# A change to a kernel

A Trainium2 kernel in raw Bass. Each change is traced through the code before it is run; then its result is given, and at the end why.

## The inputs

From the reference program:

~~~python
kernel_name = 'mk_flamingo_gated_d2_seqx_r8_1d5e99'
~~~

The reference program's inputs, by name, type and shape:

~~~text
x: float32 [64, 64, 128]
ctx_1024: float32 [64, 64, 128]
mask_BxS2_bk0: bool [64, 64]
g_xattn: float32 [2]
g_ffn: float32 [2]
L0_xattn_ln_x_g: float32 [128]
L0_xattn_ln_x_b: float32 [128]
L0_xattn_ln_l_g: float32 [128]
L0_xattn_ln_l_b: float32 [128]
L0_xattn_q_gamma: float32 [64]
L0_xattn_k_gamma: float32 [64]
L0_xattn_W_q: float32 [128, 128]
L0_xattn_W_kv: float32 [128, 256]
L0_xattn_W_out: float32 [128, 128]
L0_xattn_b_out: float32 [128]
L0_ffn_norm_g: float32 [128]
L0_ffn_norm_b: float32 [128]
L0_ffn_slot_g: float32 [128]
L0_ffn_slot_b: float32 [128]
L0_ffn_scale: float32 [1]
L0_ffn_slot_embeds: float32 [16, 64, 128]
L0_ffn_Wg: float32 [16, 128, 256]
L0_ffn_bg: float32 [16, 256]
L0_ffn_Wu: float32 [16, 128, 256]
L0_ffn_bu: float32 [16, 256]
L0_ffn_Wd: float32 [16, 256, 128]
L0_ffn_bd: float32 [16, 128]
L1_xattn_gamma_media: float32 [128]
L1_xattn_beta_media: float32 [128]
L1_xattn_gamma_lat: float32 [128]
L1_xattn_beta_lat: float32 [128]
L1_xattn_Wq: float32 [128, 1024]
L1_xattn_bq: float32 [1024]
L1_xattn_Wkv: float32 [128, 2048]
L1_xattn_bkv: float32 [2048]
L1_xattn_Wo: float32 [1024, 128]
L1_xattn_bo: float32 [128]
L1_ffn_router_w: float32 [8, 128]
L1_ffn_w_gate: float32 [8, 256, 128]
L1_ffn_w_up: float32 [8, 256, 128]
L1_ffn_w_down: float32 [8, 128, 256]
~~~

## The kernel

This version passes the check below. Parts that the changes do not touch are left out, as marked.

~~~python
from contextlib import ExitStack
import concourse.bass as bass
from concourse import mybir
F32 = mybir.dt.float32
F32R = mybir.dt.float32r
U8 = mybir.dt.uint8
U32 = mybir.dt.uint32
ALU = mybir.AluOpType
ACT = mybir.ActivationFunctionType
AX = mybir.AxisListType
P = 128
BATCHES = 64
SEQ = 64
D = 128
PAIRS = BATCHES // 2
OB = 8
OP = OB // 2
OT = OB * SEQ
OCTETS = BATCHES // OB
EPS = 1e-5
RMS_EPS = 1e-8
MASKED = -1e30
def need(eng, sem, count):
    if isinstance(count, int) and count <= 0:
        return
    eng.wait_ge(sem, count)
def walk(eng, body):
    body(-1, 1)
    body(0, 0)
    if OCTETS > 2:
        with eng.Fori(0, (OCTETS - 2) // 2) as turn:
            body(turn * 2 + 1, 1)
            body(turn * 2 + 2, 0)
    body(OCTETS - 1, 1)
def has_core(o):
    return not (isinstance(o, int) and o < 0)
def has_head(o):
    return not (isinstance(o, int) and o >= OCTETS - 1)
def column(vector):
    return vector.rearrange("(d a) -> d a", a=1)
def all_rows(vector):
    return vector.partition_broadcast(P)
def over(ap, n, at):
    ap = ap.unsqueeze(at)
    shape = list(ap.shape)
    shape[at] = n
    return ap.to_broadcast(shape)
class Chip:
    def __init__(self, nc, ins, out, keep):
        self.nc, self.ins, self.out, self.keep = nc, ins, out, keep
        sb = self.sb(keep)
        self.x = sb("x", [P, PAIRS, D])
        self.bn = sb("x_bn", [P, PAIRS, 6])
        self.stats = sb("x_stats", [P, PAIRS, 2])
        self.inv = sb("x_inv", [P, PAIRS])
        self.cstats = sb("ctx_stats", [P, PAIRS, 2])
        self.cinv = sb("ctx_inv", [P, PAIRS])
        self.ident = sb("ident", [P, P])
        self.gates = sb("gates", [P, 4])
        self.stored = keep.enter_context(nc.semaphore("out_stored"))
    def sb(self, ctx):
        def make(name, shape, dt=F32):
            return ctx.enter_context(self.nc.sbuf_tensor(name, shape, dt))
        return make
    def bank(self, ctx, name, shape=None, banks=1):
        shape = shape or [P, 512 * banks]
        return ctx.enter_context(self.nc.psum_tensor(name, shape, F32))
    def sem(self, ctx):
        sems = []
        def clear():
            self.nc.clear_and_free_semaphores(sems)
            self.nc.all_engine_barrier()
        def make(name):
            sems.append(self.nc.alloc_semaphore(name=name))
            return sems[-1]
        ctx.callback(clear)
        return make
def product3(pe, out, stationary, moving, start=True, stop=True, **more):
    pe.matmul(out, stationary[0], moving[0], start=start, stop=False, **more)
    pe.matmul(out, stationary[0], moving[1], start=False, stop=False, **more)
    return pe.matmul(out, stationary[1], moving[0], start=False, stop=stop, **more)
def tokens(ap):
    return ap.rearrange("(p b) n d -> (b n) p d", b=2)
# ... lines 84 to 92 left out
        def _(sp):
            for q in range(4):
                s = slice(q * PAIRS // 4, (q + 1) * PAIRS // 4)
                sp.dma_start(c.x[:, s, :], tokens(ins["x"])[:, s, :]).then_inc(loaded[q], 16)
            for g in range(4):
                src = ins["g_ffn" if g % 2 else "g_xattn"][g // 2:g // 2 + 1]
                sp.dma_start(graw[:, g:g + 1], src.partition_broadcast(P)).then_inc(gate_loaded, 16)
        @block.gpsimd
        def _(pool):
            pool.memset(c.ident[:], 0.0).then_inc(zeroed, 1)
            pool.wait_ge(zeroed, 1)
            pool.affine_select(out=c.ident[:], in_=c.ident[:], compare_op=ALU.not_equal, fill=1.0, base=0,
                               pattern=[[-1, P]], channel_multiplier=1)
        @block.scalar
        def _(act):
            act.wait_ge(gate_loaded, 64)
            act.activation(c.gates[:], graw[:], ACT.Tanh)
        @block.vector
        def _(dve):
            for t in range(PAIRS):
                if t % (PAIRS // 4) == 0:
                    dve.wait_ge(loaded[t // (PAIRS // 4)], 16)
                dve.bn_stats(c.bn[:, t, :], c.x[:, t, :])
def stage_attention0(c):
    nc, ins = c.nc, c.ins
    HEADS, DH = 2, 64
    with ExitStack() as ctx:
# ... lines 120 to 133 left out
        xh, ch = sb("x_hat0", [P, OP, D]), sb("ctx_hat0", [P, OP, D])
# ... lines 135 to 150 left out
        X, K = c.bank(ctx, "psX", [P, OB, P], 2), c.bank(ctx, "psK", [P, OB // 2, 2 * D], 2)
        S, T = c.bank(ctx, "psS", [P, OB, P], 2), c.bank(ctx, "psT", [P, OB, P], 2)
# ... lines 153 to 159 left out
        def half_of(g):
            return slice(g * OB // 2, (g + 1) * OB // 2)
# ... lines 162 to 179 left out
        def _(pool):
# ... lines 181 to 193 left out
            def body(o, par):
                if has_core(o):
                    for g in range(2):
                        need(pool, s["row_inv"], 2 * o + g + 1)
                        r = half_of(g)
                        pool.tensor_tensor(pr[:, r, :], pr[:, r, :], over(rs[:, r], P, 2), ALU.mult
                                           ).then_inc(s["probs_normed"], 1)
                if has_core(o):
                    need(pool, s["x_hat"], o + 1)
                    xo = c.x[:, bass.ds(4 * o, OP), :]
                    pool.tensor_tensor(xo, xo, over(gbout[:], OP, 1), ALU.add).then_inc(s["x_biased"], 1)
            walk(pool, body)
        @block.vector
        def _(dve):
# ... lines 208 to 220 left out
            dve.wait_ge(s["inv_done"], 2)
            def finish(o):
                need(dve, s["out_proj"], o + 1)
                need(dve, s["x_biased"], o + 1)
                xo = c.x[:, bass.ds(4 * o, OP), :]
                dve.scalar_tensor_tensor(fresh[:], T[:, 0:OP, :], c.gates[:, 0:1], xo, ALU.mult, ALU.add
                                         ).then_inc(s["x_new"], 1)
                keep_fresh(c, dve, o, fresh, bn, s["x_new"], s["bn"])
            def body(o, par):
# ... lines 230 to 244 left out
                if has_core(o):
                    need(dve, s["pt"], o)
                    for g in range(2):
                        r = half_of(g)
                        need(dve, s["sim"], 2 * o + g + 1)
                        dve.tensor_reduce(nmax[:, r], S[:, r, :], AX.X, ALU.max, negate=True).then_inc(s["neg_max"], 1)
                        need(dve, s["neg_max"], 2 * o + g + 1)
                        dve.tensor_tensor(pr[:, r, :], S[:, r, :], over(nmax[:, r], P, 2), ALU.add
                                          ).then_inc(s["shifted"], 1)
                    for g in range(2):
                        r = half_of(g)
                        need(dve, s["exped"], 2 * o + g + 1)
                        dve.tensor_reduce(rs[:, r], pr[:, r, :], AX.X, ALU.add).then_inc(s["row_sum"], 1)
                        need(dve, s["row_sum"], 2 * o + g + 1)
                        dve.reciprocal(rs[:, r], rs[:, r]).then_inc(s["row_inv"], 1)
                if has_head(o):
# ... lines 261 to 273 left out
                    need(dve, s["root"], h + 1)
                    dve.tensor_scalar(root[:], root[:], RMS_EPS, None, ALU.max).then_inc(s["root_max"], 1)
                    need(dve, s["root_max"], h + 1)
                    dve.reciprocal(root[:], root[:]).then_inc(s["root_inv"], 1)
# ... lines 278 to 284 left out
                    dve.tensor_tensor(qn[:].rearrange("p b (h d) -> p (b h) d", h=HEADS),
                                      q[:].rearrange("p b (h d) -> p (b h) d", h=HEADS),
                                      over(root[:, 16:24], DH, 2), ALU.mult).then_inc(s["qn"], 1)
            walk(dve, body)
            finish(OCTETS - 1)
        @block.scalar
        def _(act):
# ... lines 292 to 297 left out
            def body(o, par):
# ... lines 299 to 337 left out
                if has_core(o):
                    need(act, s["av"], o + 1)
                    need(act, s["out_proj"], o)
                    act.copy(oT[0:DH, :, :], S[0:DH, :, 0:SEQ])
                    act.copy(oT[DH:P, :, :], S[DH:P, :, SEQ:P]).then_inc(s["oT_ready"], 1)
                if has_head(o):
                    need(act, s["kt"], h + 1)
# ... lines 345 to 426 left out
def stage_experts0(c):
    nc, ins = c.nc, c.ins
    E, F = 16, 2 * P
    CH = E // 2
    EH = 2 * E
    LAST = CH * OCTETS - 1
    with ExitStack() as ctx:
# ... lines 434 to 436 left out
        wd = sb("w_down", [P, E, 2, D])
        seT = [sb(f"slotsT_{n}", [P, E * SEQ], F32R) for n in ("hi", "lo")]
        bd = sb("b_down", [P, CH, D])
        bcol = sb("b_cols", [P, 2, EH])
# ... lines 441 to 446 left out
        lnT = [[sb(f"x_normedT_{n}{i}", [P, OT], F32R) for n in ("hi", "lo")] for i in range(2)]
        ca = [sb(f"combine{i}", [P, OP, E * SEQ]) for i in range(2)]
        na, ra = sb("neg_max_c", [P, OP]), [sb(f"combine_inv{i}", [P, OP]) for i in range(2)]
        eb = [sb(f"dispatchT{i}", [P, OB, SEQ]) for i in range(2)]
        nm, rb = sb("neg_max_d", [P, OB]), sb("dispatch_inv", [P, OB])
        dn = sb("dispatch", [P, OP, P])
        ct = [sb(f"combineT{i}", [P, OP, P]) for i in range(2)]
        sl = [[sb(f"slots_{n}{i}", [P, 2, OB, SEQ], F32R) for n in ("hi", "lo")] for i in range(2)]
        gel = [sb(f"gelu{i}", [P, OT]) for i in range(2)]
        hid = [sb(f"hidden{i}", [P, 2, OT]) for i in range(2)]
        eo = [sb(f"expert_out{i}", [P, OP, D]) for i in range(2)]
        fresh, bn = sb("x_fresh1", [P, OP, D]), sb("bn_b", [P, OP, 6])
        G = [c.bank(ctx, f"psG{i}") for i in range(2)]
        U = [c.bank(ctx, f"psU{i}") for i in range(2)]
        OUT, DN = c.bank(ctx, "psOut", [P, OP, D]), c.bank(ctx, "psDown", [P, OP, D])
        M = c.bank(ctx, "psM", [P, 2, 512], 2)
        M0 = M[:, 0, :]
        M1 = M[:, 1, :].rearrange("p (t s) -> p t s", t=OP)
        names = ("wg_loaded wu_loaded wd_loaded slots_loaded vecs_loaded rows_loaded split_hi split_lo "
                 "aggr inv_a inv_b inv_done slot_bn slot_aggr slot_gb slot_hat slot_tx slot_T slot_hi slot_lo b_t b_ready "
                 "x_hat x_scaled x_normed tx lnT_hi lnT_lo la la_max la_exp la_inv la_gated lb lb_max lb_shifted lb_exp "
                 "lb_sum lb_inv eb_normed td d_ready ct_t ct_ready sl sl_hi sl_lo gate up gelu hidden down eo_ready "
                 "combined x_new bn")
        s = {n: sem("b_" + n) for n in names.split()}
# ... lines 471 to 478 left out
        wu_raw = ca[1][:].rearrange("p t n -> p (t n)").rearrange("p (e f) -> p e f", e=E)
        def exists(o, ch, ahead):
            return not isinstance(o, int) or 0 <= CH * o + ch + ahead <= LAST
        @block.sync
        def _(sp):
# ... lines 484 to 496 left out
            for e in range(2):
                sp.dma_start(bd[e * SEQ:(e + 1) * SEQ, :, :],
                             ins["L0_ffn_bd"].rearrange("(c e) d -> e c d", e=2)[e].partition_broadcast(SEQ)
                             ).then_inc(s["wd_loaded"], 16)
        @block.gpsimd
        def _(pool):
# ... lines 503 to 505 left out
            def body(o, par):
                for ch in range(CH):
                    k = o * CH + ch
                    if ch == 0 and has_head(o):
# ... lines 510 to 512 left out
                        t = xn[1 - par]
                        pool.tensor_tensor(t[:], xh[:], over(ng[:], OP, 1), ALU.mult).then_inc(s["x_scaled"], 1)
                        need(pool, s["x_scaled"], o + 2)
                        pool.tensor_tensor(t[:], t[:], over(nb[:], OP, 1), ALU.add).then_inc(s["x_normed"], 1)
                    if exists(o, ch, 2):
                        need(pool, s["lb_inv"], k + 3)
                        e = eb[ch % 2]
                        pool.tensor_tensor(e[:], e[:], over(rb[:], SEQ, 2), ALU.mult).then_inc(s["eb_normed"], 1)
            walk(pool, body)
        @block.vector
        def _(dve):
# ... lines 524 to 530 left out
            dve.wait_ge(s["slot_aggr"], CH)
            norm_scales(dve, work, [(c.stats, True), (sst, False)], s["inv_a"])
            dve.wait_ge(s["inv_b"], 2)
            dve.reciprocal(c.inv[:], work[:, 0, 0:PAIRS]).then_inc(s["inv_done"], 1)
# ... lines 535 to 548 left out
            dve.wait_ge(s["wd_loaded"], 48)
            def hidden(k, e, ch, half):
                q = 4 * k + 2 * e + half
                need(dve, s["up"], q + 1)
                need(dve, s["gelu"], q + 1)
                need(dve, s["down"], 2 * k)
                dve.scalar_tensor_tensor(hid[e][:, half, :], U[half][:], bcol[:, 1, 4 * ch + 2 * e + half:][:, 0:1],
                                         gel[half][:], ALU.add, ALU.mult).then_inc(s["hidden"], 1)
            def expert_out(k, g, ch):
                need(dve, s["down"], 2 * k + g + 1)
                need(dve, s["combined"], 2 * k + g - 1)
                dve.tensor_tensor(eo[g][:], DN[:], over(bd[:, ch, :], OP, 1), ALU.add
                                  ).then_inc(s["eo_ready"], 1)
            def finish(o, par):
                need(dve, s["combined"], 2 * CH * (o + 1))
                need(dve, s["x_normed"], o + 1)
                for p in range(OP):
                    last = dve.scalar_tensor_tensor(fresh[:, p, :], OUT[:, p, :], ra[par][:, p:p + 1],
                                                    c.x[:, 4 * o + p, :], ALU.mult, ALU.add)
                last.then_inc(s["x_new"], 1)
                keep_fresh(c, dve, o, fresh, bn, s["x_new"], s["bn"])
            def body(o, par):
                for ch in range(CH):
                    k = o * CH + ch
                    if has_core(o):
                        hidden(k, 0, ch, 0)
                        if exists(o, ch, -1):
                            expert_out(k - 1, 1, (ch - 1) % CH)
                    if exists(o, ch, 2):
                        e = eb[ch % 2]
                        need(dve, s["lb"], k + 3)
                        scores = M0.rearrange("p (b n) -> p b n", b=OB)
                        dve.tensor_reduce(nm[:], scores, AX.X, ALU.max, negate=True).then_inc(s["lb_max"], 1)
                        need(dve, s["lb_max"], k + 3)
                        need(dve, s["td"], k + 1)
                        dve.tensor_tensor(e[:], scores, over(nm[:], SEQ, 2), ALU.add).then_inc(s["lb_shifted"], 1)
                    if has_core(o):
                        hidden(k, 0, ch, 1)
                        if ch == 0 and not (isinstance(o, int) and o == 0):
                            finish(o - 1, 1 - par)
                    if ch == 0 and has_head(o):
                        need(dve, s["x_normed"], o + 1)
                        for p in range(OP):
                            t = 4 * (o + 1) + p
                            last = dve.tensor_scalar(xh[:, p, :], c.x[:, t, :], c.stats[:, t, 0:1],
                                                     c.inv[:, bass.ds(t, 1)], ALU.subtract, ALU.mult)
                        last.then_inc(s["x_hat"], 1)
                    if has_core(o):
                        hidden(k, 1, ch, 0)
                        hidden(k, 1, ch, 1)
                    if exists(o, ch, 1):
                        i = (ch + 1) % 2
                        need(dve, s["sl_hi"], k + 2)
                        need(dve, s["up"], 4 * k)
                        for b in range(2):
                            hi, lo = (sl[i][n][:].rearrange("p e (t b) n -> p e t b n", b=2)[:, :, :, b, :] for n in (0, 1))
                            last = dve.tensor_tensor(
                                lo, M[:, b, :].rearrange("p (t e n) -> p e t n", t=OP, e=2), hi.bitcast(F32), ALU.subtract)
                        last.then_inc(s["sl_lo"], 1)
                    if has_core(o):
                        expert_out(k, 0, ch)
                    if ch == 1 and has_head(o):
                        need(dve, s["lnT_hi"], o + 2)
                        need(dve, s["la"], 4 * o)
                        need(dve, s["lb"], 8 * o)
                        t = lnT[1 - par]
                        dve.tensor_tensor(t[1][:], M0, t[0][:].bitcast(F32), ALU.subtract).then_inc(s["lnT_lo"], 1)
                    if 2 <= ch < 2 + OP and has_head(o):
                        p = ch - 2
                        need(dve, s["la"], 4 * (o + 1) + p + 1)
                        need(dve, s["la_exp"], 4 * (o + 1) + p)
                        dve.tensor_reduce(na[:, p:p + 1], M[:].rearrange("p a n -> p (a n)"), AX.X, ALU.max, negate=True
                                          ).then_inc(s["la_max"], 1)
                        if p == OP - 1:
                            need(dve, s["la_exp"], 4 * (o + 2))
                            r = ra[1 - par]
                            dve.reciprocal(r[:], r[:]).then_inc(s["la_inv"], 1)
                            need(dve, s["la_inv"], o + 2)
                            dve.tensor_scalar(r[:], r[:], c.gates[:, 1:2], None, ALU.mult).then_inc(s["la_gated"], 1)
                    if exists(o, ch, 2):
                        e = eb[ch % 2]
                        need(dve, s["lb_exp"], k + 3)
                        need(dve, s["eb_normed"], k + 2)
                        dve.tensor_reduce(rb[:], e[:], AX.X, ALU.add).then_inc(s["lb_sum"], 1)
                        need(dve, s["lb_sum"], k + 3)
                        dve.reciprocal(rb[:], rb[:]).then_inc(s["lb_inv"], 1)
            walk(dve, body)
            expert_out(LAST, 1, CH - 1)
            finish(OCTETS - 1, 1)
        @block.scalar
        def _(act):
            for n, wide in enumerate((PAIRS, CH)):
                act.wait_ge(s["inv_a"], n + 1)
                act.activation(work[:, n, 0:wide], work[:, n, 0:wide], ACT.Sqrt).then_inc(s["inv_b"], 1)
            act.wait_ge(s["slot_gb"], 1)
            act.wait_ge(s["slot_tx"], 1)
            act.activation(se_T, M[:].rearrange("p a n -> p (a n)"), ACT.Identity, bias=slot_gb[:, 1:2],
                           scale=slot_gb[:, 0:1]).then_inc(s["slot_T"], 1)
            act.wait_ge(s["slot_T"], 1)
            act.copy(seT[0][:], se_T).then_inc(s["slot_hi"], 1)
            act.wait_ge(s["wg_loaded"], 16)
            act.copy(wg[0][:], wg_raw).then_inc(s["split_hi"], 1)
            act.wait_ge(s["wu_loaded"], 16)
            act.copy(wu[0][:], wu_raw).then_inc(s["split_hi"], 1)
            act.wait_ge(s["b_ready"], 1)
            act.wait_ge(s["split_lo"], 2)
            def gelu(k, e, ch, half):
                q = 4 * k + 2 * e + half
                need(act, s["gate"], q + 1)
                need(act, s["hidden"], q - 1)
                act.activation(gel[half][:], G[half][:], ACT.Gelu, bias=bcol[:, 0, 4 * ch + 2 * e + half:][:, 0:1]
                               ).then_inc(s["gelu"], 1)
            def body(o, par):
                for ch in range(CH):
                    k = o * CH + ch
                    i = (ch + 1) % 2
                    if has_core(o):
                        gelu(k, 0, ch, 0)
                        gelu(k, 0, ch, 1)
                    if exists(o, ch, 1):
                        need(act, s["td"], k + 2)
                        need(act, s["sl"], k + 1)
                        act.copy(dn[:], M1).then_inc(s["d_ready"], 1)
                    if has_core(o):
                        gelu(k, 1, ch, 0)
                    if exists(o, ch, 1):
                        need(act, s["ct_t"], k + 2)
                        need(act, s["combined"], 2 * k)
                        act.copy(ct[i][:], M1).then_inc(s["ct_ready"], 1)
                    if has_core(o):
                        gelu(k, 1, ch, 1)
                    if exists(o, ch, 1):
                        need(act, s["sl"], k + 2)
                        need(act, s["up"], 4 * k)
                        need(act, s["sl_lo"], k)
                        for b in range(2):
                            hi = sl[i][0][:].rearrange("p e (t b) n -> p e t b n", b=2)[:, :, :, b, :]
                            last = act.copy(hi, M[:, b, :].rearrange("p (t e n) -> p e t n", t=OP, e=2))
                        last.then_inc(s["sl_hi"], 1)
                    if ch == 1 and has_head(o):
                        need(act, s["tx"], o + 2)
                        need(act, s["la"], 4 * o)
                        need(act, s["lb"], 8 * o)
                        act.copy(lnT[1 - par][0][:], M0).then_inc(s["lnT_hi"], 1)
                    if exists(o, ch, 2):
                        need(act, s["lb_shifted"], k + 3)
                        act.activation(eb[ch % 2][:], eb[ch % 2][:], ACT.Exp).then_inc(s["lb_exp"], 1)
                    if 2 <= ch < 2 + OP and has_head(o):
                        p = ch - 2
                        need(act, s["la_max"], 4 * (o + 1) + p + 1)
                        need(act, s["ct_t"], 8 * o)
                        need(act, s["x_new"], o)
                        act.activation(ca[1 - par][:, p, :], M[:].rearrange("p a n -> p (a n)"), ACT.Exp,
                                       bias=na[:, p:p + 1], accum_out=ra[1 - par][:, p:p + 1]).then_inc(s["la_exp"], 1)
            walk(act, body)
        @block.tensor
        def _(pe):
# ... lines 706 to 716 left out
            pe.wait_ge(s["wd_loaded"], 48)
            def gate_up(k, e, ch, half):
                q = 4 * k + 2 * e + half
                need(pe, s["sl_hi"], k + 1)
                need(pe, s["sl_lo"], k + 1)
                x = [sl[ch % 2][n][:, e, :, :].rearrange("p b n -> p (b n)") for n in (0, 1)]
                cols = slice(half * P, (half + 1) * P)
                need(pe, s["gelu"], q - 1)
                product3(pe, G[half][:], [w[:, 2 * ch + e, cols] for w in wg], x).then_inc(s["gate"], 1)
                need(pe, s["hidden"], q - 1)
                product3(pe, U[half][:], [w[:, 2 * ch + e, cols] for w in wu], x).then_inc(s["up"], 1)
            def down(k, g, ch):
                need(pe, s["eo_ready"], 2 * k + g)
                for half in range(2):
                    need(pe, s["hidden"], 4 * k + 3 + half)
                    for j in range(OP):
                        b = OP * g + j
                        for e in range(2):
                            last = pe.matmul(DN[e * SEQ:(e + 1) * SEQ, j, :], hid[e][:, half, b * SEQ:(b + 1) * SEQ],
                                             wd[:, 2 * ch + e, half, :], start=(half == 0 and j == 0), stop=(half == 1),
                                             skip_group_check=True)
                last.then_inc(s["down"], 1)
            def combine(k, g, ch, o=None):
                need(pe, s["eo_ready"], 2 * k + g + 1)
                if g == 0:
                    need(pe, s["ct_ready"], k + 1)
                first = ch == 0 and g == 0
                if first:
                    need(pe, s["x_new"], o)
                for j in range(OP):
                    t, r = 2 * g + j // 2, slice(j % 2 * SEQ, (j % 2 + 1) * SEQ)
                    last = pe.matmul(OUT[r, t, :], ct[ch % 2][:, t, r], eo[g][:, j, :], start=first and j < 2,
                                     stop=(ch == CH - 1), skip_group_check=True)
                last.then_inc(s["combined"], 1)
            def body(o, par):
                for ch in range(CH):
                    k = o * CH + ch
                    i = (ch + 1) % 2
                    if has_core(o):
                        gate_up(k, 0, ch, 0)
                        if exists(o, ch, -1):
                            down(k - 1, 1, (ch - 1) % CH)
                            combine(k - 1, 0, (ch - 1) % CH, o)
                    if exists(o, ch, 2):
                        need(pe, s["sl_hi"], k + 1)
                        need(pe, s["sl_lo"], k + 1)
                        if ch == 2 and has_head(o):
                            need(pe, s["lnT_hi"], o + 2)
                            need(pe, s["lnT_lo"], o + 2)
                        if 3 <= ch <= 6 and has_head(o):
                            need(pe, s["la_exp"], 4 * (o + 1) + ch - 2)
                        need(pe, s["lb_shifted"], k + 2)
                        c2 = (ch + 2) % CH
                        ln = lnT[par if ch < CH - 2 else 1 - par]
                        product3(pe, M0, [w[:, c2 * P:(c2 + 1) * P] for w in seT], [w[:] for w in ln]
                                 ).then_inc(s["lb"], 1)
                    if has_core(o):
                        gate_up(k, 0, ch, 1)
                    if exists(o, ch, 1):
                        need(pe, s["eb_normed"], k + 2)
                        need(pe, s["sl_hi"], k + 1)
                        need(pe, s["sl_lo"], k + 1)
                        e = eb[i][:].rearrange("p (t b) n -> p t (b n)", b=2)
                        for t in range(OP):
                            last = pe.transpose(M1[:, t, :], e[:, t, :], c.ident[:])
                        last.then_inc(s["td"], 1)
                    if has_core(o):
                        if exists(o, ch, -1):
                            combine(k - 1, 1, (ch - 1) % CH)
                        gate_up(k, 1, ch, 0)
                    if exists(o, ch, 1):
                        need(pe, s["d_ready"], k + 2)
                        src = ca[par if ch < CH - 1 else 1 - par]
                        c1 = (ch + 1) % CH
                        if c1 == 0:
                            need(pe, s["la_exp"], 4 * (o + 2))
                        for t in range(OP):
                            last = pe.transpose(M1[:, t, :], src[:, t, c1 * P:(c1 + 1) * P], c.ident[:])
                        last.then_inc(s["ct_t"], 1)
                    if has_core(o):
                        gate_up(k, 1, ch, 1)
                    if exists(o, ch, 1):
                        need(pe, s["ct_ready"], k + 2)
                        if exists(o, ch, 2):
                            need(pe, s["lb_shifted"], k + 3)
                        src = xn[par if ch < CH - 1 else 1 - par]
                        for b in range(OB):
                            r = slice((b % 2) * SEQ, (b % 2 + 1) * SEQ)
                            last = pe.matmul(M[:, b % 2, (b // 2) * P:(b // 2 + 1) * P], src[r, b // 2, :],
                                             dn[r, b // 2, :], start=True, stop=True)
                        last.then_inc(s["sl"], 1)
                    if has_core(o):
                        down(k, 0, ch)
                    if ch == 1 and has_head(o):
                        need(pe, s["x_normed"], o + 2)
                        need(pe, s["sl_hi"], k + 2)
                        need(pe, s["sl_lo"], k + 2)
                        for t in range(OP):
                            last = pe.transpose(M[:, 0, t * P:(t + 1) * P], xn[1 - par][:, t, :], c.ident[:])
                        last.then_inc(s["tx"], 1)
                    if 2 <= ch < 2 + OP and has_head(o):
                        p = ch - 2
                        need(pe, s["sl_hi"], k + 2)
                        need(pe, s["sl_lo"], k + 2)
                        need(pe, s["lnT_hi"], o + 2)
                        need(pe, s["lnT_lo"], o + 2)
                        need(pe, s["la_exp"], 4 * (o + 1) + p)
                        for half in range(2):
                            last = product3(pe, M[:, half, :], [w[:, p * P:(p + 1) * P] for w in lnT[1 - par]],
                                            [w[:, half * 512:(half + 1) * 512] for w in seT])
                        last.then_inc(s["la"], 1)
            walk(pe, body)
            down(LAST, 1, CH - 1)
            combine(LAST, 0, CH - 1)
            combine(LAST, 1, CH - 1)
def stage_attention1(c):
    nc, ins = c.nc, c.ins
    H = 8
    HP = H // 2
    SCALE = float(D) ** -0.5
    with ExitStack() as ctx:
        sb, sem = c.sb(ctx), c.sem(ctx)
        ctx_sb = sb("ctx1", [P, PAIRS, D])
        work = sb("inv_work2", [P, 1, PAIRS])
        wq, wkv, wo = sb("w_q1", [P, H, D]), sb("w_kv1", [P, 2 * H, D]), sb("w_o1", [P, H, D])
        wT = [sb(f"w_{n}T1", [P, H, D]) for n in "qkv"]
        a = [sb(f"A_{n}", [P, H, D], F32R) for n in ("hi", "lo")]
        a_raw = sb("A_raw", [P, H, D])
        bh = sb("B", [P, H, D])
        b_rows = sb("b_rows1", [H, 2, D])
        b_cols = sb("b_cols1", [P, 2, H])
        bv_all = sb("bv_all", [P, H, P])
        cq = sb("cq", [P, H])
        bo, gbo = sb("b_o1", [P, D]), sb("gated_b_o1", [P, D])
        cols = sb("norm_cols1", [P, 4])
        xh, ch = sb("x_hat2", [P, OP, D]), sb("ctx_hat2", [P, OP, D])
        kvT = [sb(f"kv_inT{i}", [P, OB, P]) for i in range(2)]
        kvN = [sb(f"kv_in2_{i}", [P, OB, D]) for i in range(2)]
        lat = [sb(f"latents_{n}", [P, OB, SEQ], F32R) for n in ("hi", "lo")]
        qT = [sb(f"qAT{i}", [P, OB, H, SEQ]) for i in range(2)]
        pr = [sb(f"probs1_{i}", [P, HP, P]) for i in range(4)]
        nmax, rs = [sb(f"neg_max1_{i}", [P, HP]) for i in range(2)], sb("row_sum1", [P, HP])
# ... lines 859 to 861 left out
        S = [c.bank(ctx, f"psS{i}", [P, HP, P]) for i in range(2)]
        X = c.bank(ctx, "psX2", [P, OB, P], 2)
        Q, T = c.bank(ctx, "psQ"), c.bank(ctx, "psT2", [P, HP, P])
        Y, O = c.bank(ctx, "psY"), c.bank(ctx, "psO2")
        WX = [(X[:, 0:HP, :], X[:, HP:H, :]), (S[0][:], S[1][:]), (T[:], Q[:].rearrange("p (h d) -> p h d", h=HP))]
        names = ("w_loaded o_loaded cols_loaded rows_loaded aggr inv_a inv_b inv_done wt wT_ready bt "
                 "b_ready bv_ready a_prod a_raw a_hi a_lo cq_prod cq_ready b_prod bh_ready bo_prod bo_ready gbo_ready "
                 "x_hat ctx_hat tx kvT lat_hi lat_lo kn kvN q q_ready scores neg_max shifted exped row_sum row_inv normed "
                 "tp probsT av yT out x_biased x_new bn x_kept")
        s = {n: sem("c_" + n) for n in names.split()}
        ctx_loaded = [sem(f"c_ctx_loaded{n}") for n in range(4)]
        block = ctx.enter_context(nc.Block())
        def exists(o, j, back):
            return not isinstance(o, int) or 0 <= OB * o + j - back < BATCHES
        def q_bank(o, h):
            return Y if not has_core(o) and h % 2 else Q
        def parity(par, j, back):
            return par if j >= back else 1 - par
        def slots(eng, slot):
            def body(o, par):
                for j in range(OB):
                    slot(o, par, j)
            walk(eng, body)
            for j in range(6):
                slot(OCTETS, 0, j)
# ... lines 887 to 901 left out
        def _(pool):
            pool.wait_ge(s["b_ready"], 1)
            pool.tensor_copy(bv_all[:], over(b_cols[:, 1, :], P, 2)).then_inc(s["bv_ready"], 1)
            pool.wait_ge(s["bo_ready"], 1)
            pool.tensor_scalar(gbo[:], bo[:], c.gates[:, 2:3], None, ALU.mult).then_inc(s["gbo_ready"], 1)
            pool.wait_ge(s["gbo_ready"], 1)
            def slot(o, par, j):
                n = o * OB + j
                if exists(o, j, 1):
                    need(pool, s["row_inv"], n)
                    p = pr[(j - 1) % 4]
                    pool.tensor_tensor(p[:], p[:], over(rs[:], P, 2), ALU.mult).then_inc(s["normed"], 1)
                if j == 0 and has_head(o):
                    need(pool, s["x_hat"], o + 2)
                    xo = c.x[:, bass.ds(4 * (o + 1), OP), :]
                    pool.tensor_tensor(xo, xo, over(gbo[:], OP, 1), ALU.add).then_inc(s["x_biased"], 1)
                if j == 1 and has_head(o):
                    need(pool, s["kvT"], 2 * (o + 2))
                    need(pool, s["lat_hi"], o + 2)
                    need(pool, s["q"], 8 * (o + 1))
                    pool.tensor_tensor(lat[1][:], kvT[1 - par][:, :, SEQ:P], lat[0][:].bitcast(F32), ALU.subtract
                                       ).then_inc(s["lat_lo"], 1)
            slots(pool, slot)
        @block.vector
        def _(dve):
            x_stats(c, dve, s["aggr"])
            norm_scales(dve, work, [(c.stats, True)], s["inv_a"])
            dve.wait_ge(s["inv_b"], 1)
            dve.reciprocal(c.inv[:], work[:, 0, :]).then_inc(s["inv_done"], 1)
            dve.wait_ge(s["inv_done"], 1)
            def hats(h):
                need(dve, s["tx"], h)
                for p in range(OP):
                    t = OP * h + p
                    last = dve.tensor_scalar(xh[:, p, :], c.x[:, t, :], c.stats[:, t, 0:1],
                                             c.inv[:, bass.ds(t, 1)], ALU.subtract, ALU.mult)
                last.then_inc(s["x_hat"], 1)
                for p in range(OP):
                    t = OP * h + p
                    last = dve.tensor_scalar(ch[:, p, :], ctx_sb[:, t, :], c.cstats[:, t, 0:1],
                                             c.cinv[:, bass.ds(t, 1)], ALU.subtract, ALU.mult)
                last.then_inc(s["ctx_hat"], 1)
# ... lines 944 to 960 left out
            dve.wait_ge(s["bo_prod"], 1)
            dve.tensor_tensor(bo[:], O[:, 0:D], bo[:], ALU.add).then_inc(s["bo_ready"], 1)
            def slot(o, par, j):
                n = o * OB + j
                if j == 0 and has_head(o) and has_core(o):
                    hats(o + 1)
                if exists(o, j, 0):
                    need(dve, s["scores"], n + 1)
                    dve.tensor_reduce(nmax[j % 2][:], S[j % 2][:], AX.X, ALU.max, negate=True).then_inc(s["neg_max"], 1)
                    need(dve, s["neg_max"], n + 1)
                    need(dve, s["tp"], n - 3)
                    dve.tensor_tensor(pr[j % 4][:], S[j % 2][:], over(nmax[j % 2][:], P, 2), ALU.add).then_inc(s["shifted"], 1)
                if exists(o, j, 1):
                    need(dve, s["exped"], n)
                    need(dve, s["normed"], n - 1)
                    dve.tensor_reduce(rs[:], pr[(j - 1) % 4][:], AX.X, ALU.add).then_inc(s["row_sum"], 1)
                    need(dve, s["row_sum"], n)
                    dve.reciprocal(rs[:], rs[:]).then_inc(s["row_inv"], 1)
                if j % 2 == 1 and exists(o, j, 5):
                    t = 4 * o + (j - 5) // 2
                    need(dve, s["out"], t + 1)
                    need(dve, s["x_biased"], o + (1 if j >= 5 else 0))
                    need(dve, s["x_kept"], t)
                    dve.scalar_tensor_tensor(fresh[:], O[:, 0:D], c.gates[:, 2:3], c.x[:, t, :], ALU.mult, ALU.add
                                             ).then_inc(s["x_new"], 1)
                    need(dve, s["x_new"], t + 1)
# ... lines 987 to 992 left out
        def _(act):
# ... lines 994 to 999 left out
            def q_out(o, par, h):
                Q = q_bank(o, h)
                need(act, s["q"], 8 * (o + 1) + h + 1)
                need(act, s["scores"], 8 * o)
                act.activation(qT[1 - par][:, :, h, :], Q[:].rearrange("p (b n) -> p b n", b=OB), ACT.Identity,
                               bias=cq[:, h:h + 1], scale=SCALE).then_inc(s["q_ready"], 1)
# ... lines 1006 to 1040 left out
        def _(pe):
# ... lines 1042 to 1072 left out
            def q_in(o, par, h):
                Q = q_bank(o, h)
                need(pe, s["lat_lo"], o + 2)
                need(pe, s["q_ready"], 8 * (o + 1) + h - (not has_core(o)))
                product3(pe, Q[:], [w[:, h, :] for w in a], [w[:].rearrange("p b n -> p (b n)") for w in lat]
                         ).then_inc(s["q"], 1)
            def slot(o, par, j):
                n = o * OB + j
                if exists(o, j, 0):
# ... lines 1082 to 1084 left out
                    for hp in range(HP):
                        last = pe.matmul(S[j % 2][:, hp, :],
                                         qT[par][:, j, 2 * hp:2 * hp + 2, :].rearrange("p h n -> p (h n)"),
                                         kvT[par][:, j, :], start=True, stop=True)
                    last.then_inc(s["scores"], 1)
                if 2 <= j <= 5 and has_head(o):
                    q_in(o, par, 2 * (j - 2))
# ... lines 1092 to 1129 left out
def stage_experts1(c):
    nc, ins = c.nc, c.ins
    E, HALVES = 8, 2
    WB = E * HALVES // OP
    TAKEN = -3e38
    with ExitStack() as ctx:
# ... lines 1136 to 1153 left out
        G = [c.bank(ctx, f"psG3_{i}") for i in range(2)]
        U = [c.bank(ctx, f"psU3_{i}") for i in range(2)]
        Y = [c.bank(ctx, f"psY3_{i}", [P, OP, D]) for i in range(2)]
        TX = [c.bank(ctx, f"psTX3_{i}") for i in range(2)]
        LT = Y[1][0:E].rearrange("p a b -> p (a b)")
        WX = [G[0], U[0], G[1], U[1]]
        L = Y[0][:].rearrange("p a b -> p (a b)")[:, 0:PAIRS * E].rearrange("p (t e) -> p t e", e=E)
# ... lines 1161 to 1165 left out
        def octets(eng, body):
            body(0)
            with eng.Fori(1, OCTETS) as o:
                body(o)
# ... lines 1170 to 1177 left out
            def body(o):
                need(sp, s["added"], E * (o + 1))
                sp.dma_start(tokens(c.out)[:, bass.ds(4 * o, OP), :], c.x[:, bass.ds(4 * o, OP), :]
                             ).then_inc(c.stored, 16)
# ... lines 1182 to 1184 left out
        def _(pool):
            for e in range(E):
                pool.memset(order[:, e:e + 1], float(E - e)).then_inc(s["order_ready"], 1)
        @block.vector
        def _(dve):
# ... lines 1190 to 1196 left out
            def x_hat(o):
                need(dve, s["tx"], o - 1)
                for p in range(OP):
                    t = OP * o + p
                    last = dve.tensor_scalar(xh[o % 2][:, p, :], c.x[:, t, :], c.stats[:, t, 0:1], c.inv[:, t:t + 1],
                                             ALU.subtract, ALU.mult)
                last.then_inc(s["x_hat"], 1)
            def weight_lo(k):
                dve.wait_ge(s["w_hi"], k + 1)
                r = slice(k % WB * OP, (k % WB + 1) * OP)
                dve.tensor_tensor(wgu[k // WB][1][:, r, :], WX[k % 4][:].rearrange("p (a b) -> p a b", b=P),
                                  wgu[k // WB][0][:, r, :].bitcast(F32), ALU.subtract).then_inc(s["w_lo"], 1)
# ... lines 1209 to 1222 left out
            for k in range(2):
                dve.tensor_reduce(top[:, k, :], logits[:], AX.X, ALU.max).then_inc(s["route"], 1)
                dve.wait_ge(s["route"], route + 1)
                dve.tensor_tensor(eq[:], logits[:], over(top[:, k, :], E, 2), ALU.is_equal).then_inc(s["route"], 1)
                dve.wait_ge(s["route"], route + 2)
                dve.tensor_tensor(eq[:], eq[:], over(order[:], PAIRS, 1), ALU.mult).then_inc(s["route"], 1)
                dve.wait_ge(s["route"], route + 3)
                dve.tensor_reduce(first[:], eq[:], AX.X, ALU.max).then_inc(s["route"], 1)
                dve.wait_ge(s["route"], route + 4)
                dve.tensor_tensor(taken[k][:], eq[:], over(first[:], E, 2), ALU.is_equal).then_inc(s["route"], 1)
                dve.wait_ge(s["route"], route + 5)
                route += 5
# ... lines 1235 to 1240 left out
            dve.wait_ge(s["ratio"], 1)
            dve.tensor_scalar(share[:, 0, :], ratio[:], 1.0, None, ALU.add).then_inc(s["route"], 1)
            dve.wait_ge(s["route"], route + 2)
            dve.reciprocal(share[:, 0, :], share[:, 0, :]).then_inc(s["route"], 1)
# ... lines 1245 to 1252 left out
            dve.wait_ge(s["route"], route + 7)
            dve.tensor_tensor(cw[:], taken[0][:], taken[1][:], ALU.add).then_inc(s["cw_ready"], 1)
            dve.wait_ge(s["cw_ready"], 1)
            def add(o, e):
                need(dve, s["down"], E * o + e + 1)
                need(dve, s["added"], E * o + e)
                for p in range(OP):
                    t = OP * o + p
                    last = dve.scalar_tensor_tensor(c.x[:, t, :], Y[e % 2][:, p, :], cw[:, t, e:e + 1], c.x[:, t, :],
                                                    ALU.mult, ALU.add)
                last.then_inc(s["added"], 1)
            def body(o):
                for e in range(E):
                    q = 2 * (E * o + e)
                    for half in range(HALVES):
# ... lines 1268 to 1270 left out
                        dve.tensor_tensor(hid[e % 2][:, half, :], U[half][:], act_[half][:], ALU.mult
                                          ).then_inc(s["hidden"], 1)
                    if e > 0:
                        add(o, e - 1)
# ... lines 1275 to 1284 left out
            def logits_out(o):
                act.wait_ge(s["lT"], o + 1)
                need(act, s["logits"], o - 1)
                act.copy(logitsT[o % 2][:], LT).then_inc(s["lT_copied"], 1)
# ... lines 1289 to 1305 left out
            def body(o):
                for e in range(E):
                    q = 2 * (E * o + e)
                    for half in range(HALVES):
                        need(act, s["gate"], q + half + 1)
                        need(act, s["hidden"], q + half - 1)
                        act.activation(act_[half][:], G[half][:], ACT.Silu).then_inc(s["silu"], 1)
            octets(act, body)
        @block.tensor
        def _(pe):
            pe.wait_ge(s["router_loaded"], 16)
            pe.transpose(Y[1][:, 0, 0:E], r_raw[:], c.ident[0:E, 0:E]).then_inc(s["rt"], 1)
            def router(o):
                pe.wait_ge(s["ln_hi"], o + 1)
                pe.wait_ge(s["ln_lo"], o + 1)
                need(pe, s["lT_copied"], o)
                for n, (a, b) in enumerate(((1, 1), (1, 0), (0, 1), (0, 0))):
                    last = pe.matmul(LT, rw[a][:], lnT[b][:, o, :], start=(n == 0), stop=(n == 3))
                last.then_inc(s["lT"], 1)
            def router_turned(o):
                pe.wait_ge(s["lT_copied"], o + 1)
                for p in range(OP):
                    last = pe.transpose(L[:, OP * o + p, :], logitsT[o % 2][:, p * P:(p + 1) * P], c.ident[0:E, 0:E])
                last.then_inc(s["logits"], 1)
# ... lines 1330 to 1356 left out
            pe.wait_ge(s["wd_ready"], WB)
            def down(o, e):
                q = E * o + e
                need(pe, s["hidden"], 2 * (q + 1))
                if isinstance(o, int) and q < 2:
                    pe.wait_ge(s["copied"], 1)
                need(pe, s["added"], q - 1)
                for t in range(OP):
                    for half in range(HALVES):
                        last = pe.matmul(Y[e % 2][:, t, :], hid[e % 2][:, half, t * P:(t + 1) * P],
                                         wd[:, HALVES * e + half, :], start=(half == 0), stop=(half == 1))
                last.then_inc(s["down"], 1)
            def body(o):
                for e in range(E):
# ... lines 1371 to 1385 left out
def keep_fresh(c, dve, o, fresh, bn, made, bn_done):
    need(dve, made, o + 1)
    for p in range(OP):
        dve.bn_stats(bn[:, p, :], fresh[:, p, :]).then_inc(bn_done, 1)
    dve.tensor_scalar(c.x[:, bass.ds(4 * o, OP), :], fresh[:], 1.0, None, ALU.mult)
    need(dve, bn_done, 4 * o + 4)
    dve.tensor_scalar(c.bn[:, bass.ds(4 * o, OP), :], bn[:], 1.0, None, ALU.mult)
def x_stats(c, dve, done):
    for t in range(PAIRS):
        dve.bn_aggr(c.stats[:, t, :], c.bn[:, t, :]).then_inc(done, 1)
    dve.wait_ge(done, PAIRS)
def norm_scales(dve, work, sources, done):
    for n, (stats, twice) in enumerate(sources):
        a, b = (1.0 + EPS, EPS * EPS) if twice else (1.0, EPS)
        dve.tensor_scalar(work[:, n, 0:stats.shape[1]], stats[:, :, 1], a, b, ALU.mult, ALU.add).then_inc(done, 1)
def program(nc, ins, out, stages=(stage_start, stage_attention0, stage_experts0, stage_attention1, stage_experts1)):
    with ExitStack() as keep:
        c = Chip(nc, ins, out, keep)
        for stage in stages:
            stage(c)
def kernel(**inputs):
# ... lines 1407 to 1411 left out
    for name, value in inputs.items():
        a = np.ascontiguousarray(value)
        arrays[f"in_{name}"] = a
        ins[name] = nc.dram_tensor(f"in_{name}", a.shape, mybir.dt.from_np(a.dtype), kind="ExternalInput").ap()
    out = nc.dram_tensor("out", (BATCHES, SEQ, D), F32, kind="ExternalOutput").ap()
# ... lines 1417 to 1420 left out
~~~

## The check

Each version is built for the chip and then run in the instruction-level simulator with its race detector on. The run must end, and the outputs must be finite and agree with the reference within bounds. A version can fail by a data race, a semaphore race, a deadlock, NaN or inf, wrong values, a read of memory that it has not written, or a refusal by the build. The simulator fills memory that was never written with NaN and refuses most reads of bytes that still belong to an earlier tile.

## Change 1, to the kernel above

~~~diff
--- before.py
+++ after.py
@@ -753,10 +753,9 @@
                     k = o * CH + ch
                     i = (ch + 1) % 2
                     if has_core(o):
-                        gate_up(k, 0, ch, 0)
-                        if exists(o, ch, -1):
-                            down(k - 1, 1, (ch - 1) % CH)
-                            combine(k - 1, 0, (ch - 1) % CH, o)
+                        for e in range(2):
+                            for half in range(2):
+                                gate_up(k, e, ch, half)
                     if exists(o, ch, 2):
                         need(pe, s["sl_hi"], k + 1)
                         need(pe, s["sl_lo"], k + 1)
@@ -770,8 +769,8 @@
                         ln = lnT[par if ch < CH - 2 else 1 - par]
                         product3(pe, M0, [w[:, c2 * P:(c2 + 1) * P] for w in seT], [w[:] for w in ln]
                                  ).then_inc(s["lb"], 1)
-                    if has_core(o):
-                        gate_up(k, 0, ch, 1)
+                    if has_core(o) and exists(o, ch, -1):
+                        combine(k - 1, 1, (ch - 1) % CH)
                     if exists(o, ch, 1):
                         need(pe, s["eb_normed"], k + 2)
                         need(pe, s["sl_hi"], k + 1)
@@ -781,9 +780,7 @@
                             last = pe.transpose(M1[:, t, :], e[:, t, :], c.ident[:])
                         last.then_inc(s["td"], 1)
                     if has_core(o):
-                        if exists(o, ch, -1):
-                            combine(k - 1, 1, (ch - 1) % CH)
-                        gate_up(k, 1, ch, 0)
+                        down(k, 0, ch)
                     if exists(o, ch, 1):
                         need(pe, s["d_ready"], k + 2)
                         src = ca[par if ch < CH - 1 else 1 - par]
@@ -794,7 +791,7 @@
                             last = pe.transpose(M1[:, t, :], src[:, t, c1 * P:(c1 + 1) * P], c.ident[:])
                         last.then_inc(s["ct_t"], 1)
                     if has_core(o):
-                        gate_up(k, 1, ch, 1)
+                        down(k, 1, ch)
                     if exists(o, ch, 1):
                         need(pe, s["ct_ready"], k + 2)
                         if exists(o, ch, 2):
@@ -806,7 +803,7 @@
                                              dn[r, b // 2, :], start=True, stop=True)
                         last.then_inc(s["sl"], 1)
                     if has_core(o):
-                        down(k, 0, ch)
+                        combine(k, 0, ch, o)
                     if ch == 1 and has_head(o):
                         need(pe, s["x_normed"], o + 2)
                         need(pe, s["sl_hi"], k + 2)
@@ -826,8 +823,6 @@
                                             [w[:, half * 512:(half + 1) * 512] for w in seT])
                         last.then_inc(s["la"], 1)
             walk(pe, body)
-            down(LAST, 1, CH - 1)
-            combine(LAST, 0, CH - 1)
             combine(LAST, 1, CH - 1)
 def stage_attention1(c):
     nc, ins = c.nc, c.ins
~~~

### Trace

1. The diff, all in the tensor queue of `stage_experts0`.
   - Hunk 1: the slot of chunk k now opens with four `gate_up` calls (banks G[0], U[0], G[1], U[1]; semaphores `gate`, `up`; waits on `gelu`, `hidden`). `down(k-1, 1)` and `combine(k-1, 0)` leave that place.
   - Hunk 2: `gate_up(k, 0, ch, 1)` after the `lb` product gives way to `combine(k-1, 1)` (OUT, `combined`).
   - Hunk 3: after the `td` transposes, `combine(k-1, 1)` and `gate_up(k, 1, ch, 0)` are replaced by `down(k, 0, ch)` (DN, `down`).
   - Hunk 4: after the `ct_t` transposes, `gate_up(k, 1, ch, 1)` is replaced by `down(k, 1, ch)`.
   - Hunk 5: after the `sl` matmuls, `down(k, 0, ch)` is replaced by `combine(k, 0, ch, o)`.
   - Hunk 6: the tail keeps only `combine(LAST, 1, CH - 1)`.
   The vector, scalar and gpsimd queues are unchanged.

2. Body o = -1. `has_core(-1)` is false, so no `gate_up`, `down` or `combine` runs, before or after the change. `exists(-1, ch, 2)` holds for 8·(-1)+ch+2 >= 0, so for ch = 6 and 7, and `lb` reaches 2. `exists(-1, ch, 1)` holds only for ch = 7, so `td`, `ct_t` and `sl` each reach 1. The scalar queue performs hi copy 1 and the vector queue lo subtraction 1. This body keeps the order of the passing version.

3. Body o = 0, ch = 0, k = 0, on the tensor queue. `gate_up(0,0,0,0)`: q = 0; `need(pe, s["sl_hi"], k + 1)` and the `sl_lo` wait want 1, met by step 2. The `gelu` and `hidden` counts are -1, so `need` returns. `gate` = 1, `up` = 1. `gate_up(0,0,0,1)`: q = 1, counts 0, no wait. `gate` = 2, `up` = 2.
   `gate_up(0,1,0,0)`: q = 2, wants `gelu` >= 1 and then `hidden` >= 1. `gate_up(0,1,0,1)`: q = 3, wants `gelu` >= 2 and then `hidden` >= 2. Can both `hidden` counts arrive while the tensor queue stands inside the four calls?

4. Scalar queue at k = 0: `gelu(k, 0, ch, 0)` wants `gate` 1 and `hidden` -1; `gelu(k, 0, ch, 1)` wants `gate` 2 and `hidden` 0. Both run, so `gelu` = 2. Then comes `need(act, s["td"], k + 2)`, which wants `td` >= 2, and `td` is 1. The scalar queue stops there. The two `gelu` waits of the tensor queue are met.

5. Vector queue at k = 0: `hidden(k, 0, ch, 0)` has q = 0 and wants `up` >= 1, `gelu` >= 1 and `down` 0. It runs, so `hidden` = 1. `exists(0, 0, -1)` is false (-1 < 0), so `expert_out` is skipped. Next, `exists(0, 0, 2)` is true, and `need(dve, s["lb"], k + 3)` wants `lb` >= 3. Only after that block does `hidden(k, 0, ch, 1)` stand, which would raise `hidden` to 2. With `hidden` = 1, `gate_up(0,1,0,0)` passes, giving `gate` = 3 and `up` = 3.

6. Who raises `lb` to 3? The only producer is `product3(pe, M0, ...).then_inc(s["lb"], 1)`, once per slot with `exists(o, ch, 2)`. Two increments came in body -1, so the third is the one of slot k = 0. In the changed code that product stands after all four `gate_up` calls. The last of these, q = 3, issues its G[1] product (`gate` = 4) and then holds at `need(pe, s["hidden"], q - 1)` with count 2.
   The cycle: the tensor queue waits for `hidden` 2; the vector queue waits for `lb` 3 before `hidden(0,0,0,1)`; `lb` 3 is behind the tensor queue's wait.
   Can the tensor engine pass it? The Trainium skill's page "TensorE: Matmul & The Clock Gate" allows only LDWEIGHTS to be pulled ahead, while MATMULs stay in program order, so the `lb` matmul cannot overtake the blocked one.

7. Does another engine break the cycle? The scalar queue waits for `td` 2, whose transposes also stand behind the blocked `gate_up`. The gpsimd queue at k = 0 wants `lb_inv` 3, which needs the vector queue to go on. Nothing else increments `hidden` or `lb`. In the earlier order the tensor queue issued `lb` 3 between `gate_up(k,0,ch,0)` and `gate_up(k,0,ch,1)`, so the vector wait was met first. The hang is closed by the printed lines.

8. Hunk 4 taken alone: `down(0, 1, 0)` wants `eo_ready` >= 2·0+1 = 1. That comes from `expert_out(k, 0, ch)` on the vector queue, which stands after the lo subtraction with `need(dve, s["sl_hi"], k + 2)`, that is 2. The scalar queue gives `sl_hi` 2 only after `need(act, s["sl"], k + 2)`, and the tensor queue's `sl` 2 now comes after `down(0, 1, 0)`. This is a second cycle, never reached because the first stops the queue earlier.

9. The remaining places, briefly. `combine(k, 0, ch, o)` wants `eo_ready` 2k+1, and its `sl` matmuls come before it. For k = 8o, `x_new` >= o asks for `finish(o-1)`, which wants `combined` 16·o; `combine(k-1, 1)` gives that in the same slot before it. The tail is balanced: combined counts are 2 per k, the last from `combine(LAST, 1, CH - 1)`. No unordered access appears before the stop: G[0] is rewritten after `gelu` 1, U[0] after `hidden` 1, and G[1] after `gelu` 2. No operand, shape or allocation changes, so nothing gives the build an operand to refuse.

10. Weighing. The cycle of steps 3 to 7 is met at the first chunk of the first octet, in straight-line code before the hardware loop of `stage_experts0`, on every schedule. The cycle of step 8 lies behind it. Before the stop, the changed order issues only gate and up products with their waits met. The forecast is a hang: the tensor queue at `hidden` >= 2, the vector queue at `lb` >= 3, and the scalar queue at `td` >= 2.

Verdict before the run: it deadlocks (chance of passing: 2 in 100).

### Result

The version deadlocked.

~~~text
DeadlockException: Deadlock detected!
simulate(): machine quiescent with 22 timeline(s) still parked — deadlock:
  core 0 I-1544: parked on SemWait { wait: SyncWait { sync_type: semaphore, id: 123, ant_name: Some("b_x_hat"), wait_mode: sem_ge_imm, wait_value: Some(2), wait_reg: None }, receive_overhead_ns: 35 }
  core 0 I-1802: parked on SemWait { wait: SyncWait { sync_type: semaphore, id: 134, ant_name: Some("b_lb"), wait_mode: sem_ge_imm, wait_value: Some(3), wait_reg: None }, receive_overhead_ns: 7 }
  core 0 I-3682: parked on SemWait { wait: SyncWait { sync_type: semaphore, id: 141, ant_name: Some("b_td"), wait_mode: sem_ge_imm, wait_value: Some(2), wait_reg: None }, receive_overhead_ns: 4 }
[cut]
~~~

## Trying a fix

Steps 6 and 7 found it: I-1802 waits for `b_lb` 3 and I-3682 for `b_td` 2; the tensor queue's line is cut. The repair must put `hidden(k, 0, ch, 1)` before the `lb` wait and `expert_out(k, 0, ch)` before `sl_lo`, curing step 8 too.

~~~diff
--- before.py
+++ after.py
@@ -575,4 +575,5 @@
                         if exists(o, ch, -1):
                             expert_out(k - 1, 1, (ch - 1) % CH)
+                        hidden(k, 0, ch, 1)
                     if exists(o, ch, 2):
                         e = eb[ch % 2]
@@ -584,5 +585,4 @@
                         dve.tensor_tensor(e[:], scores, over(nm[:], SEQ, 2), ALU.add).then_inc(s["lb_shifted"], 1)
                     if has_core(o):
-                        hidden(k, 0, ch, 1)
                         if ch == 0 and not (isinstance(o, int) and o == 0):
                             finish(o - 1, 1 - par)
@@ -597,4 +597,5 @@
                         hidden(k, 1, ch, 0)
                         hidden(k, 1, ch, 1)
+                        expert_out(k, 0, ch)
                     if exists(o, ch, 1):
                         i = (ch + 1) % 2
@@ -606,6 +607,4 @@
                                 lo, M[:, b, :].rearrange("p (t e n) -> p e t n", t=OP, e=2), hi.bitcast(F32), ALU.subtract)
                         last.then_inc(s["sl_lo"], 1)
-                    if has_core(o):
-                        expert_out(k, 0, ch)
                     if ch == 1 and has_head(o):
                         need(dve, s["lnT_hi"], o + 2)
@@ -666,16 +665,14 @@
                         gelu(k, 0, ch, 0)
                         gelu(k, 0, ch, 1)
+                        gelu(k, 1, ch, 0)
+                        gelu(k, 1, ch, 1)
                     if exists(o, ch, 1):
                         need(act, s["td"], k + 2)
                         need(act, s["sl"], k + 1)
                         act.copy(dn[:], M1).then_inc(s["d_ready"], 1)
-                    if has_core(o):
-                        gelu(k, 1, ch, 0)
                     if exists(o, ch, 1):
                         need(act, s["ct_t"], k + 2)
                         need(act, s["combined"], 2 * k)
                         act.copy(ct[i][:], M1).then_inc(s["ct_ready"], 1)
-                    if has_core(o):
-                        gelu(k, 1, ch, 1)
                     if exists(o, ch, 1):
                         need(act, s["sl"], k + 2)
~~~

`hidden` 4k+2 no longer waits for `lb`, and `eo_ready` 2k+1 precedes `sl_lo`. A third cycle is closed as well: `down(k, 0, ch)` needs `hidden` 4k+4, whose `gelu` 4k+4 stood behind the `ct_t` wait. All four `gelu` calls now come first. Each semaphore keeps its order of increments, so buffer guards count the same events. The left-out gpsimd waits remain a small risk; passing is likely. Chance of passing: 90 in 100.

The patched version passed the check.

The run confirms that the patched order ends, free of races and with right values; it was not run on a chip. The patch cures the fault and keeps the whole regrouping. "The repair must put `hidden(k, 0, ch, 1)`" is too strong: the `lb` product before the fourth `gate_up` would also open that cycle. The same holds for its second half: `down(k, 1, ch)` after the `sl` matmuls would open the cycle of step 8. Neither alternative was run. It gives up the interleaving of `gelu(k, 1, ...)` with the scalar copies. No hunk was tested alone.

## Why change 1 failed

The deciding rule is in the code: a semaphore wait cannot be met by an increment that stands behind it, whether in the same queue or through a chain of other queues' waits. Before the change, the `lb` product between `gate_up(k, 0, ch, 0)` and `gate_up(k, 0, ch, 1)` protected these lines. By the Trainium skill's TensorE page MATMULs keep program order, so a chip would hang too.

The trace in hindsight. Steps 3 to 6 decided it. Step 7 is false in "The gpsimd queue at k = 0 wants `lb_inv` 3": the queue is parked earlier, on `x_hat` 2, which the vector queue would give after its `lb` block. The wait's own line is likely among those left out there, and the cycle does not depend on it.

Step 8's second cycle is sound by the code but was not run. The patched version lacks it, because `expert_out(k, 0, ch)` precedes the `sl_hi` wait. The trace left a further cycle unnamed: `down(0, 0, 0)` wants `hidden` 4, which needs `gelu` 4, and `gelu(k, 1, ch, 1)` stood behind `ct_t` 2, issued after that `down`. It was not run either, and the patched version removes it by placing all four `gelu` calls before the `td` and `ct_t` waits.

To carry over. When a change regroups the matmuls of one queue across a software-pipelined slot, walk the first full slot on every engine, and check that each wait's producer does not stand, directly or through other queues, behind a wait for work that is issued only after the first wait.
